# A change to a kernel

A Trainium2 kernel in raw Bass. Each change is traced through the code before it is run; then its result is given, and at the end why.

## The inputs

From the reference program:

~~~python
kernel_name = 'mk_conv_seq_d2_conv_nchw128_r2_345388'
~~~

The reference program's inputs, by name, type and shape:

~~~text
x: float32 [8, 64, 64, 64]
L0_conv_gn_g: float32 [64]
L0_conv_gn_b: float32 [64]
L0_conv_ciw: float32 [64, 64]
L0_conv_cib: float32 [64]
L0_conv_pe: float32 [1000, 64]
L0_conv_ln1g: float32 [64]
L0_conv_ln1b: float32 [64]
L0_conv_wq: float32 [64, 64]
L0_conv_bq: float32 [64]
L0_conv_wk: float32 [64, 64]
L0_conv_bk: float32 [64]
L0_conv_wv: float32 [64, 64]
L0_conv_bv: float32 [64]
L0_conv_win: float32 [192, 64]
L0_conv_bin_: float32 [192]
L0_conv_wout: float32 [64, 64]
L0_conv_bout: float32 [64]
L0_conv_ln2g: float32 [64]
L0_conv_ln2b: float32 [64]
L0_conv_w1: float32 [128, 64]
L0_conv_b1: float32 [128]
L0_conv_w2: float32 [128, 64]
L0_conv_b2: float32 [128]
L0_conv_w3: float32 [64, 128]
L0_conv_b3: float32 [64]
L0_conv_cow: float32 [64, 64]
L0_conv_cob: float32 [64]
L1_conv_w1: float32 [64, 64, 3, 3]
L1_conv_b1: float32 [64]
L1_conv_w2: float32 [64, 64, 3, 3]
L1_conv_b2: float32 [64]
~~~

## The kernel

This version passes the check below. Parts that the changes do not touch are left out, as marked.

~~~python
import concourse.bass as bass
from concourse import mybir
from contextlib import ExitStack
B, C, HW = 8, 64, 64
HEADS = 8
HD = C // HEADS
HID = 2 * C
PIX = HW * HW
TILE = 2 * HW
TILES = PIX // TILE
PAIRS = B // 2
P = 2 * C
SLOTS = HW // 2 + 1
PADW = HW + 2
STEPS = 3
H_STEP = 1.0 / 3.0
TAPS = 3
POOL_I = 3
F32, F32R = mybir.dt.float32, mybir.dt.float32r
ALU, ACT, AX = mybir.AluOpType, mybir.ActivationFunctionType, mybir.AxisListType
K_ID, K_CEN, K_GRP, K_MEAN, K_END = 0, P, 2 * P, 3 * P, 3 * P + 2
def wait(eng, sem, n):
    if isinstance(n, int) and n <= 0:
        return
    eng.wait_ge(sem, n)
def setup_weights(nc, d, s, top):
    with ExitStack() as ctx:
        def sb(name, shape, dt=F32):
            return ctx.enter_context(nc.sbuf_tensor(name, shape, dt))
        def ps(name, shape):
            return ctx.enter_context(nc.psum_tensor(name, shape, F32))
        def sem(name):
            return ctx.enter_context(nc.semaphore(name))
# ... lines 34 to 74 left out
        ident, center = top["consts"][:, K_ID:K_ID + P], top["consts"][:, K_CEN:K_CEN + P]
# ... lines 76 to 101 left out
        def x_pair(p):
            return d["x"][2 * p:2 * p + 2].rearrange("b c h w -> (b c) (h w)")
# ... lines 104 to 106 left out
            def link(ins, name=None):
                n[0] += 1
                ins.then_inc(dve_done, 1)
                dve.wait_ge(dve_done, n[0])
                if name:
                    at[name] = n[0]
# ... lines 113 to 128 left out
            link(dve.tensor_copy(top["cowT"][:, :], pt[1][:, C:2 * C]))
            for k in range(2):
                link(dve.tensor_copy(cowrep[:, k, :], pt[1][0:C, C:2 * C]), "cowT")
# ... lines 132 to 134 left out
            link(dve.tensor_copy(top["w2T"][:, :], pt[2][:, HID:2 * HID]), "w1raw")
# ... lines 136 to 151 left out
            link(dve.tensor_copy(top["w3T"][:, :], pt[1][:, 0:C]))
            dve.wait_ge(pe_done, 9)
            link(dve.tensor_tensor(top["cols"][:, 4:5], pt[2][:, 0:1], top["cols"][:, 4:5], ALU.add))
            link(dve.tensor_tensor(top["cols"][:, 2:3], pt[2][:, 8:9], top["cols"][:, 2:3], ALU.add))
            link(dve.tensor_scalar(top["cols"][:, 8:9], top["cols"][:, 7:8], H_STEP, None, ALU.mult), "small")
# ... lines 157 to 199 left out
        @block.sync
        def _(sp):
            for k, (dst, src) in enumerate(loads):
                if k % 2 == 0:
                    sp.dma_start(dst, src).then_inc(loaded, 16)
            for p in range(PAIRS):
                if p >= 2:
                    sp.wait_ge(dve_done, at[f"x{p - 2}"])
                sp.dma_start(xst[p % 2][:, :], x_pair(p)).then_inc(xin[p % 2], 16)
            sp.wait_ge(dve_done, at["beta"])
            sp.dma_start(top["wcat"][C:C + 1, :, :], beta[:, :]).then_inc(beta_moved, 16)
            sp.wait_ge(beta_moved, 16)
        @block.scalar
        def _(act):
            for k, (dst, src) in enumerate(loads):
                if k % 2 == 1:
                    act.dma_start(dst, src).then_inc(loaded, 16)
        @block.gpsimd
        def _(pool):
            pool.wait_ge(dve_done, at["gvar"])
            pool.tensor_tensor(ga[:, :], gvar[:, :], gexp[:, :], ALU.pow).then_inc(rs_ready, 1)
        @block.tensor
        def _(pe):
            def need(name):
                pe.wait_ge(dve_done, at[name])
            pe.wait_ge(loaded, all_loaded)
            for t in range(3):
                m = pe.transpose(pt[0][0:C, C * t:C * (t + 1)], win[:, t, :], ident[0:C, 0:C])
            m.then_inc(pe_done, 1)
            pe.transpose(pt[1][:, 0:C], wout2[:, :, :].rearrange("p a b -> p (a b)"), ident[0:C, 0:C])
            pe.transpose(pt[1][0:C, 2 * C:2 * C + B], pen[:, :], ident[0:B, 0:B])
            pe.transpose(pt[1][:, C:2 * C], cow2[:, :, :].rearrange("p a b -> p (a b)"),
                         ident[0:C, 0:C]).then_inc(pe_done, 1)
            pe.transpose(pt[2][:, 0:HID], w1n[:, :, :].rearrange("p a b -> p (a b)"), ident)
            pe.transpose(pt[2][:, HID:2 * HID], w2n[:, :, :].rearrange("p a b -> p (a b)"),
                         ident).then_inc(pe_done, 1)
            need("wiT")
            for t in range(3):
                m = pe.matmul(pt[3][0:C, C * t:C * (t + 1)], wqkv[:, t, :], wiT[:, t, :], start=True, stop=True)
            m.then_inc(pe_done, 1)
            need("rq")
            pe.matmul(pt[4][0:C, 0:3 * C], center[0:C, 0:C], rqg[:, :], start=True, stop=True).then_inc(pe_done, 1)
            pe.matmul(pt[5][:, 0:3 * C], reps[:, 0, :], rq[:, :], start=True, stop=False)
            for t in range(3):
                pe.matmul(pt[5][:, C * t:C * (t + 1)], reps[:, 1 + t, :], wiT[:, t, :], start=False, stop=False)
            pe.matmul(pt[5][:, 0:3 * C], ones1[:, :], binr[:, :], start=False, stop=True).then_inc(pe_done, 1)
            need("basis")
            pe.matmul(pt[0][0:C, 0:4 * C], ciw[:, :], basis[:, :], start=True, stop=True).then_inc(pe_done, 1)
            need("cowT")
            pe.matmul(pt[1][:, 0:C], w3n[:, :], top["cowT"][0:C, :], start=True, stop=True).then_inc(pe_done, 1)
            need("w1raw")
            pe.matmul(pt[2][:, 0:1], cowrep[:, :, :].rearrange("p a b -> p (a b)"), vec[:, B3:B3 + 1],
                      start=True, stop=True)
            pe.matmul(pt[2][:, 8:9], w1raw[0:C, :], vec[:, LN2B:LN2B + 1], start=True, stop=True)\
                .then_inc(pe_done, 1)
            for k in range(2):
                need(f"cw{k}")
                if k:
                    need("cwout0")
                for ky in range(TAPS):
                    for kx in range(TAPS):
                        m = pe.transpose(pt[3 + ky][:, C * kx:C * (kx + 1)],
                                         cw2[:, TAPS * ky + kx, :, :].rearrange("p a b -> p (a b)"), ident[0:C, 0:C])
                m.then_inc(pe_done, 1)
            need("means")
            pe.matmul(pt[6][:, 0:PAIRS], group, means[:, :], start=True, stop=True).then_inc(pe_done, 1)
            need("wvar")
            for k, src in enumerate((means, wvar)):
                for e in range(2):
                    m = pe.matmul(pt[7][0:C, B * k + PAIRS * e:B * k + PAIRS * (e + 1)], group[:, C * e:C * (e + 1)],
                                  src[:, :], start=True, stop=True)
            m.then_inc(pe_done, 1)
            need("gb")
            pe.matmul(pt[0][0:C, 0:B], wall[:, 0:C], gb[:, :], start=True, stop=True).then_inc(pe_done, 1)
            need("cvec")
            pe.matmul(pt[1][0:B, 0:4 * C], cvec[:, :], basis[:, :], start=True, stop=True).then_inc(pe_done, 1)
def attention_block(nc, d, top):
    with ExitStack() as ctx:
        def sb(name, shape, dt=F32):
            return ctx.enter_context(nc.sbuf_tensor(name, shape, dt))
        def ps(name, shape):
            return ctx.enter_context(nc.psum_tensor(name, shape, F32))
        def sem(name):
            return ctx.enter_context(nc.semaphore(name))
        N = PAIRS * TILE
        S = B * B * HEADS
        raw = [sb(f"raw{k}", [P, B, 4 * C]) for k in range(2)]
        qkv = [sb(f"qkv{k}", [P, B, 3 * C]) for k in range(2)]
        xr = [sb(f"xr{k}", [P, B, HW]) for k in range(2)]
        prod1 = sb("prod1", [P, HD, S])
        prod2 = sb("prod2", [P, B, B * C])
# ... lines 291 to 294 left out
        var2 = sb("var2", [P, B])
        scoresT = sb("scoresT", [P, 4, P])
        smax = sb("smax", [P, C])
        shifted = sb("shifted", [P, S])
        exps = sb("exps", [P, S])
        den = sb("den", [P, C])
        rden = sb("rden", [P, C])
        attn = sb("attn", [P, S])
        z = sb("z", [P, N])
        z1 = sb("z1", [P, N])
        cen2 = sb("cen2", [P, N])
        sq2 = sb("sq2", [P, N])
        tn2 = sb("tn2", [P, N])
        gel = [sb(f"gel{e}", [P, N]) for e in range(2)]
        gated = [sb(f"gated{e}", [P, N]) for e in range(2)]
        q_ps = [ps(f"q_ps{k}", [P, 2, 4 * C]) for k in range(2)]
        b2 = ps("b2", [P, 512])
        b3 = ps("b3", [P, 512])
        b4 = ps("b4", [P, 512])
        b5 = ps("b5", [P, 512])
        b6 = ps("b6", [P, 512])
        b7 = ps("b7", [P, 512])
        xt_in = [sem("xt_in0"), sem("xt_in1")]
        xr_in = [sem("xr_in0"), sem("xr_in1")]
        qkv_mm, scoresT_mm, scores_mm, av_mm = sem("qkv_mm"), sem("scoresT_mm"), sem("scores_mm"), sem("av_mm")
        z1_mm, cen2_mm, g_mm, var2_mm = sem("z1_mm"), sem("cen2_mm"), sem("g_mm"), sem("var2_mm")
        rstd2_mm, a_mm, out_mm = sem("rstd2_mm"), sem("a_mm"), sem("out_mm")
        raw_out, scoresT_out, z_out, z1_out = sem("raw_out"), sem("scoresT_out"), sem("z_out"), sem("z1_out")
        sq2_out, cen2_out, exp_out, gelu_out = sem("sq2_out"), sem("cen2_out"), sem("exp_out"), sem("gelu_out")
        stats_done, tiny_done, smax_done, shift_done = sem("stats_done"), sem("tiny_done"), sem("smax_done"), sem("shift_done")
        den_done, rden_done, qkv_done, p1_dve = sem("den_done"), sem("rden_done"), sem("qkv_done"), sem("p1_dve")
        p2_dve, tn2_done, gated_done, x_done = sem("p2_dve"), sem("tn2_done"), sem("gated_done"), sem("x_done")
        var2_done = sem("var2_done")
        rstd1_done, rstd2_done, attn_done = sem("rstd1_done"), sem("rstd2_done"), sem("attn_done")
        p1_pool, p2_pool = sem("p1_pool"), sem("p2_pool")
        ident, center = top["consts"][:, K_ID:K_ID + P], top["consts"][:, K_CEN:K_CEN + P]
        cmean = top["consts"][:, K_MEAN:K_MEAN + 2]
        cols = top["cols"]
        ND, NP = B - POOL_I, POOL_I
        x_flat = d["x"].rearrange("b c h w -> c b (h w)")
        x_rows = d["x"].rearrange("b c h w -> c b h w")
        xs = top["xs"]
        def p1_product(eng, k, i):
            v = qkv[k]
            q = v[:, i, 0:C].rearrange("p (e h) -> p e h", h=HEADS).unsqueeze(2).broadcast_to([P, HD, B, HEADS])
            kk = v[:, :, C:2 * C].rearrange("p j (e h) -> p e j h", h=HEADS)
            out = prod1[:, :, C * i:C * (i + 1)].rearrange("p e (j h) -> p e j h", h=HEADS)
            return eng.tensor_tensor(out, q, kk, ALU.mult)
        def p2_product(eng, k, j):
            a = attn[:, :].rearrange("p (i j h) -> p j i h", i=B, j=B)[:, j].unsqueeze(3).broadcast_to([P, B, HEADS, HD])
            v = qkv[k][:, j, 2 * C:3 * C].rearrange("p (h e) -> p h e", h=HEADS).unsqueeze(1).broadcast_to([P, B, HEADS, HD])
            out = prod2[:, j, :].rearrange("p (i h e) -> p i h e", i=B, h=HEADS)
            return eng.tensor_tensor(out, a, v, ALU.mult)
        def pe_qkv(pe, t, k, g):
            if g == 0:
                pe.wait_ge(xt_in[k], 16 * ((t - k) // 2 + 1) if isinstance(t, int) else (t - k) * 8 + 16)
            wait(pe, raw_out, 4 * t + g - 1)
            for e in range(2):
                m = pe.matmul(q_ps[g % 2][:, e, :], top["xt"][k][:, 2 * g + e, :], top["wcat"][:, 2 * g + e, :],
                              start=True, stop=True)
            m.then_inc(qkv_mm, 1)
        def pe_scores_t(pe, t):
            wait(pe, p1_dve, ND * (t + 1))
            wait(pe, p1_pool, NP * (t + 1))
            wait(pe, tn2_done, t - 1)
            for blk in range(4):
                for e in range(HD):
                    m = pe.matmul(b2[:, P * blk:P * (blk + 1)], prod1[:, e, P * blk:P * (blk + 1)], ident,
                                  start=(e == 0), stop=(e == HD - 1), is_transpose=True)
            m.then_inc(scoresT_mm, 1)
        def pe_scores(pe, t):
            wait(pe, scoresT_out, t + 1)
            wait(pe, shift_done, t)
            for blk in range(4):
                m = pe.transpose(b3[:, P * blk:P * (blk + 1)], scoresT[:, blk, :], ident)
            m.then_inc(scores_mm, 1)
        def pe_av(pe, t):
            wait(pe, p2_dve, ND * (t + 1))
            wait(pe, p2_pool, NP * (t + 1))
            wait(pe, gated_done, 2 * t - 1)
            for p in range(PAIRS):
                for j in range(B):
                    m = pe.matmul(b4[:, TILE * p:TILE * (p + 1)], prod2[:, j, P * p:P * (p + 1)], ident,
                                  start=(j == 0), stop=(j == B - 1), is_transpose=True)
            m.then_inc(av_mm, 1)
        def pe_z1(pe, t, k):
            wait(pe, z_out, t + 1)
            wait(pe, x_done, 4 * t)
            pe.matmul(b5[:, :], top["woutT"][:, :], z[:, :], start=True, stop=False)
            for p in range(PAIRS):
                m = pe.matmul(b5[:, TILE * p:TILE * (p + 1)], traw[k][:, 2 * p:2 * p + 2, :], ident,
                              start=False, stop=(p == PAIRS - 1), is_transpose=True)
            m.then_inc(z1_mm, 1)
        traw = [sb(f"traw{k}", [P, B, C]) for k in range(2)]
        def pe_center(pe, t):
            wait(pe, z1_out, t + 1)
            pe.matmul(b4[:, :], center, z1[:, :], start=True, stop=True).then_inc(cen2_mm, 1)
        def pe_g(pe, t, e):
            if e == 0:
                wait(pe, gated_done, 2 * t)
            half = slice(C * e, C * e + C)
            pe.matmul((b6, b7)[e][:, :], top["w2T"][half, :], z1[half, :], start=True, stop=True).then_inc(g_mm, 1)
        def pe_var2(pe, t):
            wait(pe, sq2_out, t + 1)
            for p in range(PAIRS):
                m = pe.matmul(b2[:, 2 * p:2 * p + 2], sq2[:, TILE * p:TILE * (p + 1)], cmean, start=True, stop=True)
            m.then_inc(var2_mm, 1)
        def pe_rstd2(pe, t):
            wait(pe, rrep_done, t + 1)
            for p in range(PAIRS):
                m = pe.transpose(b2[:, TILE * p:TILE * (p + 1)],
                                 rrep[:, 2 * p:2 * p + 2, :].rearrange("p a b -> p (a b)"), ident)
            m.then_inc(rstd2_mm, 1)
        rrep = sb("rrep", [P, B, C])
        rrep_done = sem("rrep_done")
        def pe_a(pe, t, e):
            if e == 0:
                wait(pe, tn2_done, t + 1)
            wait(pe, gelu_out, 2 * t + e + 1)
            half = slice(C * e, C * e + C)
            pe.matmul((b4, b6)[e][:, :], top["w1T"][half, :], tn2[half, :], start=True, stop=True).then_inc(a_mm, 1)
        def rows(ap, r):
            return ap.rearrange("p (q r w) -> p r q w", q=PAIRS, r=2)[:, r]
        def pe_cow(pe, t, e):
            half = slice(C * e, C * e + C)
            for r in range(2):
                dst = slice(C * (1 - r), C * (1 - r) + C)
                pe.matmul((b5, b7)[e][dst, 0:PAIRS * HW], top["cowT"][half, :], rows(z1[half, :], r),
                          start=True, stop=False)
        def pe_out(pe, t, e):
            wait(pe, gated_done, 2 * t + e + 1)
            for r in range(2):
                dst = slice(C * (1 - r), C * (1 - r) + C)
                m = pe.matmul((b5, b7)[e][dst, 0:PAIRS * HW], top["w3T"][:, :], rows(gated[e][:, :], r),
                              start=False, stop=True)
            m.then_inc(out_mm, 1)
        def act_raw(act, t, k, g):
            wait(act, qkv_mm, 4 * t + g + 1)
            if g == 0:
                wait(act, z1_mm, t - 1)
                wait(act, qkv_done, B * (t - 1))
            act.activation(traw[k][:, 2 * g:2 * g + 2, :], q_ps[g % 2][:, :, 0:C], ACT.Identity)
            act.activation(raw[k][:, 2 * g:2 * g + 2, C:4 * C], q_ps[g % 2][:, :, C:4 * C], ACT.Identity)\
                .then_inc(raw_out, 1)
        def act_scores_t(act, t):
            wait(act, scoresT_mm, t + 1)
            wait(act, scores_mm, t)
            act.activation(scoresT[:, :, :].rearrange("p a b -> p (a b)"), b2[:, :], ACT.Identity).then_inc(scoresT_out, 1)
        def act_z(act, t):
            wait(act, av_mm, t + 1)
            wait(act, z1_mm, t)
            act.activation(z[:, :], b4[:, :], ACT.Identity).then_inc(z_out, 1)
        def act_z1(act, t):
            wait(act, z1_mm, t + 1)
            act.activation(z1[:, :], b5[:, :], ACT.Identity, bias=cols[:, 1:2]).then_inc(z1_out, 1)
        def act_center(act, t):
            wait(act, cen2_mm, t + 1)
            wait(act, var2_mm, t)
            wait(act, tn2_done, t)
            act.activation(sq2[:, :], b4[:, :], ACT.Square).then_inc(sq2_out, 1)
            act.activation(cen2[:, :], b4[:, :], ACT.Identity).then_inc(cen2_out, 1)
        def act_exp(act, t):
            wait(act, shift_done, t + 1)
            wait(act, attn_done, t)
            wait(act, den_done, t)
            act.activation(exps[:, :], shifted[:, :], ACT.Exp, scale=float(HD) ** -0.5).then_inc(exp_out, 1)
        def act_gelu(act, t, e):
            wait(act, g_mm, 2 * t + e + 1)
            wait(act, gated_done, 2 * t + e - 1)
            act.activation(gel[e][:, :], (b6, b7)[e][:, :], ACT.Gelu, bias=cols[:, 3:4]).then_inc(gelu_out, 1)
        def dve_softmax_max(dve, t):
            wait(dve, scores_mm, t + 1)
            wait(dve, shift_done, t)
            view = b3[:, :].rearrange("p (i j h) -> p i h j", i=B, j=B)
            dve.tensor_reduce(smax[:, :].rearrange("p (i h) -> p i h", i=B), view, AX.X, ALU.max).then_inc(smax_done, 1)
            wait(dve, smax_done, t + 1)
            wait(dve, exp_out, t)
            top_of = smax[:, :].rearrange("p (i h) -> p i h", i=B).unsqueeze(2).broadcast_to([P, B, B, HEADS])
            dve.tensor_tensor(shifted[:, :].rearrange("p (i j h) -> p i j h", i=B, j=B),
                              b3[:, :].rearrange("p (i j h) -> p i j h", i=B, j=B), top_of, ALU.subtract)\
                .then_inc(shift_done, 1)
        def dve_softmax_sum(dve, t):
            wait(dve, exp_out, t + 1)
            wait(dve, rden_done, t)
            dve.tensor_reduce(den[:, :].rearrange("p (i h) -> p i h", i=B),
                              exps[:, :].rearrange("p (i j h) -> p i h j", i=B, j=B), AX.X, ALU.add).then_inc(den_done, 1)
            wait(dve, den_done, t + 1)
            wait(dve, attn_done, t)
            dve.reciprocal(rden[:, :], den[:, :]).then_inc(rden_done, 1)
        def dve_stats(dve, t, k, g):
            wait(dve, raw_out, 4 * t + g + 1)
            if g == 0:
                wait(dve, tiny_done, 5 * t)
            for i in (2 * g, 2 * g + 1):
                dve.bn_stats(st1[:, i, :], traw[k][:, i, :]).then_inc(stats_done, 1)
        def dve_var1(dve, t):
            wait(dve, stats_done, B * (t + 1))
            wait(dve, rstd1_done, t)
            dve.tensor_tensor(tiny[:, 0, :], st1[:, :, 1], st1[:, :, 4], ALU.subtract).then_inc(tiny_done, 1)
            dve.tensor_tensor(tiny[:, 1, :], st1[:, :, 2], st1[:, :, 5], ALU.add).then_inc(tiny_done, 1)
            wait(dve, tiny_done, 5 * t + 2)
            dve.scalar_tensor_tensor(tiny[:, 2, :], tiny[:, 0, :], C / 4.0, tiny[:, 0, :], ALU.mult, ALU.mult)\
                .then_inc(tiny_done, 1)
            wait(dve, tiny_done, 5 * t + 3)
            dve.tensor_tensor(tiny[:, 2, :], tiny[:, 2, :], tiny[:, 1, :], ALU.add).then_inc(tiny_done, 1)
            wait(dve, tiny_done, 5 * t + 4)
            dve.tensor_scalar(tiny[:, 3, :], tiny[:, 2, :], 1.0 / C, 1e-5, ALU.mult, ALU.add).then_inc(tiny_done, 1)
        def dve_qkv(dve, t, k):
            wait(dve, rstd1_done, t + 1)
            wait(dve, p2_pool, NP * (t - 1))
            wait(dve, p2_dve, ND * (t - 1))
            for i in range(B):
                dve.scalar_tensor_tensor(qkv[k][:, i, :], raw[k][:, i, C:4 * C], rstd1[:, i:i + 1], top["brep"][:, :],
                                         ALU.mult, ALU.add).then_inc(qkv_done, 1)
        def dve_p1(dve, t, k):
            wait(dve, qkv_done, B * (t + 1))
            wait(dve, scoresT_mm, t)
            for i in range(ND):
                p1_product(dve, k, i).then_inc(p1_dve, 1)
        def dve_rrep(dve, t):
            wait(dve, rstd2_done, t + 1)
            wait(dve, rstd2_mm, t)
            dve.tensor_scalar(rrep[:, :, :], rstd2[:, :].unsqueeze(2).broadcast_to([P, B, C]), 1.0, None, ALU.mult)\
                .then_inc(rrep_done, 1)
        def dve_p2(dve, t, k, js):
            wait(dve, attn_done, t + 1)
            wait(dve, av_mm, t)
            for j in js:
                p2_product(dve, k, j).then_inc(p2_dve, 1)
        def dve_var2(dve, t):
            wait(dve, var2_mm, t + 1)
            wait(dve, rstd2_done, t)
            dve.tensor_scalar(var2[:, :], b2[:, 0:B], 1e-5, None, ALU.add).then_inc(var2_done, 1)
        def dve_tn2(dve, t):
            wait(dve, rstd2_mm, t + 1)
            wait(dve, cen2_out, t + 1)
            wait(dve, a_mm, 2 * t)
            dve.tensor_tensor(tn2[:, :], b2[:, :], cen2[:, :], ALU.mult).then_inc(tn2_done, 1)
        def dve_gated(dve, t, e):
            wait(dve, a_mm, 2 * t + e + 1)
            wait(dve, gelu_out, 2 * t + e + 1)
            wait(dve, out_mm, 2 * t + e - 1)
            dve.scalar_tensor_tensor(gated[e][:, :], (b4, b6)[e][:, :], cols[:, 2:3], gel[e][:, :], ALU.add, ALU.mult)\
                .then_inc(gated_done, 1)
        def dve_x(dve, t, k):
            if isinstance(t, int):
                dve.wait_ge(xr_in[k], 32 * ((t - k) // 2 + 1))
            else:
                dve.wait_ge(xr_in[k], (t - k) * 16 + 32)
            for e in range(2):
                wait(dve, out_mm, 2 * t + e + 1)
                for r in range(2):
                    half = slice(C * (1 - r), C * (1 - r) + C)
                    dve.scalar_tensor_tensor(
                        xs[half, e::2, bass.ds(t + r, 1), :].rearrange("p q s w -> p q (s w)"),
                        (b5, b7)[e][half, 0:PAIRS * HW].rearrange("p (q w) -> p q w", q=PAIRS),
                        cols[half, 4:5], xr[k][half, e::2, :], ALU.add, ALU.add).then_inc(x_done, 1)
        def pool_rstd1(pool, t):
            wait(pool, tiny_done, 5 * t + 5)
            wait(pool, qkv_done, B * t)
            pool.tensor_tensor(rstd1[:, :], tiny[:, 3, :], top["half"][:, :], ALU.pow).then_inc(rstd1_done, 1)
        def pool_attn(pool, t):
            wait(pool, rden_done, t + 1)
            wait(pool, p2_dve, ND * t)
            wait(pool, p2_pool, NP * t)
            r = rden[:, :].rearrange("p (i h) -> p i h", i=B).unsqueeze(2).broadcast_to([P, B, B, HEADS])
            pool.tensor_tensor(attn[:, :].rearrange("p (i j h) -> p i j h", i=B, j=B),
                               exps[:, :].rearrange("p (i j h) -> p i j h", i=B, j=B), r, ALU.mult).then_inc(attn_done, 1)
        def pool_p2(pool, t, k, js):
            wait(pool, attn_done, t + 1)
            wait(pool, av_mm, t)
            for j in js:
                p2_product(pool, k, j).then_inc(p2_pool, 1)
        def pool_rstd2(pool, t):
            wait(pool, var2_done, t + 1)
            wait(pool, rrep_done, t)
            pool.tensor_tensor(rstd2[:, :], var2[:, :], top["half"][:, :], ALU.pow).then_inc(rstd2_done, 1)
        def pool_p1(pool, t, k):
            wait(pool, qkv_done, B * (t + 1))
            wait(pool, scoresT_mm, t)
            for i in range(ND, B):
                p1_product(pool, k, i).then_inc(p1_pool, 1)
        def sp_xt(sp, t, k):
            wait(sp, qkv_mm, 4 * (t - 1))
            src = x_flat[:, :, bass.ds(t * TILE, TILE)]
            sp.dma_start(top["xt"][k][0:C, :, :], src).then_inc(xt_in[k], 16)
        def sp_xr(sp, t, k):
            wait(sp, x_done, 4 * (t - 1))
            for r in range(2):
                half = slice(C * (1 - r), C * (1 - r) + C)
                sp.dma_start(xr[k][half, :, :],
                             x_rows[:, :, bass.ds(2 * t + r, 1), :].rearrange("c b r w -> c b (r w)")).then_inc(xr_in[k], 16)
        def pe_iteration(pe, t, k, fin, mid, new):
            if fin:
                pe_av(pe, t)
            if mid:
                pe_scores_t(pe, t + 1)
            if fin:
                pe_z1(pe, t, k)
            if mid:
                pe_scores(pe, t + 1)
            if new:
                for g in range(3):
                    pe_qkv(pe, t + 2, k, g)
            if fin:
                pe_center(pe, t)
            if new:
                pe_qkv(pe, t + 2, k, 3)
            if fin:
                pe_g(pe, t, 0)
                pe_var2(pe, t)
                pe_g(pe, t, 1)
                pe_cow(pe, t, 0)
                pe_rstd2(pe, t)
                pe_a(pe, t, 0)
                pe_a(pe, t, 1)
                pe_cow(pe, t, 1)
                pe_out(pe, t, 0)
                pe_out(pe, t, 1)
        def act_iteration(act, t, k, fin, mid, new):
            if fin:
                act_z(act, t)
            if mid:
                act_scores_t(act, t + 1)
            if fin:
                act_z1(act, t)
            if new:
                act_raw(act, t + 2, k, 0)
                act_raw(act, t + 2, k, 1)
            if mid:
                act_exp(act, t + 1)
            if fin:
                act_center(act, t)
            if new:
                act_raw(act, t + 2, k, 2)
                act_raw(act, t + 2, k, 3)
            if fin:
                act_gelu(act, t, 0)
                act_gelu(act, t, 1)
        def dve_iteration(dve, t, k, fin, mid, new):
            if mid:
                dve_softmax_max(dve, t + 1)
            if new:
                dve_stats(dve, t + 2, k, 0)
                dve_stats(dve, t + 2, k, 1)
            if mid:
                dve_softmax_sum(dve, t + 1)
            if new:
                dve_stats(dve, t + 2, k, 2)
                dve_stats(dve, t + 2, k, 3)
                dve_var1(dve, t + 2)
            if fin:
                dve_var2(dve, t)
            if mid:
                dve_p2(dve, t + 1, 1 - k, range(0, 2))
            if fin:
                dve_rrep(dve, t)
            if mid:
                dve_p2(dve, t + 1, 1 - k, range(2, ND))
            if fin:
                dve_tn2(dve, t)
            if new:
                dve_qkv(dve, t + 2, k)
            if fin:
                dve_gated(dve, t, 0)
                dve_gated(dve, t, 1)
            if new:
                dve_p1(dve, t + 2, k)
            if fin:
                dve_x(dve, t, k)
        def pool_iteration(pool, t, k, fin, mid, new):
            if mid:
                pool_attn(pool, t + 1)
            if new:
                pool_rstd1(pool, t + 2)
            if fin:
                pool_rstd2(pool, t)
            if mid:
                pool_p2(pool, t + 1, 1 - k, range(ND, B))
            if new:
                pool_p1(pool, t + 2, k)
        def sp_iteration(sp, t, k, fin, mid, new):
            if new:
                if not isinstance(t, int) or t + 4 < TILES:
                    sp_xt(sp, t + 4, k)
                sp_xr(sp, t + 2, k)
        def run(eng, iteration):
            for t in range(-2, 2):
                iteration(eng, t, t % 2, t >= 0, t >= -1, True)
            with eng.Fori(1, TILES // 2 - 2) as pair:
                for k in range(2):
                    iteration(eng, pair * 2 + k, k, True, True, True)
            for t in range(TILES - 4, TILES):
                iteration(eng, t, t % 2, True, t + 1 < TILES, t + 2 < TILES)
        block = ctx.enter_context(nc.Block())
        @block.tensor
        def _(pe):
            run(pe, pe_iteration)
        @block.scalar
        def _(act):
            run(act, act_iteration)
        @block.vector
        def _(dve):
            run(dve, dve_iteration)
        @block.gpsimd
        def _(pool):
            run(pool, pool_iteration)
        @block.sync
        def _(sp):
            sp_xt(sp, 0, 0)
            sp_xt(sp, 1, 1)
            run(sp, sp_iteration)
def conv_steps(nc, d, top):
    with ExitStack() as ctx:
        def sb(name, shape, dt=F32):
            return ctx.enter_context(nc.sbuf_tensor(name, shape, dt))
        def sem(name):
            return ctx.enter_context(nc.semaphore(name))
        xs, cols = top["xs"], top["cols"]
        a_hi, a_lo = (sb(n, [P, SLOTS, PADW], F32R) for n in ("a_hi", "a_lo"))
        m_hi, m_lo = (sb(n, [P, SLOTS + 1, PADW], F32R) for n in ("m_hi", "m_lo"))
        RING = 3
        evac = [sb(f"evac{k}", [P, 8, HW]) for k in range(RING)]
        result = sb("result", [P, SLOTS, HW])
        banks = [ctx.enter_context(nc.psum_tensor(f"conv{k}", [P, 8, HW], F32)) for k in range(8)]
        zeroed, conv_mm, evac_out, split_x, split_m = sem("zeroed"), sem("conv_mm"), sem("evac_out"), sem("split_x"), sem("split_m")
        x_added, hi_done, result_done, stored = sem("x_added"), sem("hi_done"), sem("result_done"), sem("stored")
        QA = [(8 * q, 8) for q in range(4)] + [(SLOTS - 1, 1)]
        QM = [(8 * q, 8) for q in range(4)]
        PER_STEP = len(QA) + len(QM)
        PER_IMAGE = STEPS * PER_STEP
        tiles = [(s, c, q) for s in range(STEPS) for c in range(2) for q in range(len((QM, QA)[c]))]
        NA, NM = len(QA), len(QM)
        def bank_free(n):
            before = [k for k in range(n) if k % 8 == n % 8]
            return before[-1] + 1 if before else [k for k in range(PER_IMAGE) if k % 8 == n % 8][-1] + 1 - PER_IMAGE
        def pe_image(pe, img, first):
            for n, (s, c, q) in enumerate(tiles):
                base = img * PER_IMAGE
                need = bank_free(n)
                if not (first and need <= 0):
                    pe.wait_ge(evac_out, base + need)
                if c == 0:
# ... lines 738 to 751 left out
                m.then_inc(conv_mm, 1)
        def act_image(act, img, first):
            for n, (s, c, q) in enumerate(tiles):
                act.wait_ge(conv_mm, img * PER_IMAGE + n + 1)
                s0, cnt = (QM, QA)[c][q]
                if not (first and n < RING):
                    act.wait_ge(*freed(img, n))
                if c == 0:
                    act.activation(evac[n % RING][:, 0:cnt, :], banks[n % 8][:, 0:cnt, :], ACT.Relu,
                                   bias=cols[:, 6:7]).then_inc(evac_out, 1)
                else:
                    act.activation(evac[n % RING][:, 0:cnt, :], banks[n % 8][:, 0:cnt, :], ACT.Identity,
                                   bias=cols[:, 8:9], scale=H_STEP).then_inc(evac_out, 1)
        def freed(img, n):
            k = n - RING
            back = 0 if k >= 0 else 1
            s, c, q = tiles[k % PER_IMAGE]
            if c == 0:
                return split_m, (img * (NM * STEPS)) + (NM * s + q + 1 - back * NM * STEPS)
            return x_added, (img * (XA * STEPS)) + (XA * s + adds(q + 1) - back * XA * STEPS)
        XA = NA + 1
        def adds(q):
            return q + 1 if q else 0
        def split(dve, src, hi, lo, img, count, what):
            dve.tensor_scalar(hi, src, 1.0, None, ALU.mult).then_inc(hi_done, 1)
            dve.wait_ge(hi_done, count)
            dve.tensor_tensor(lo, src, hi.bitcast(F32), ALU.subtract).then_inc(what, 1)
        HI = (NA + NM) * STEPS
        def x_of(img, s0, cnt):
            return xs[:, bass.ds(img, 1), s0:s0 + cnt, :].rearrange("p b s w -> p (b s) w")
        def first_split(dve, img, n0):
            for q, (s0, cnt) in enumerate(QA):
                split(dve, x_of(img, s0, cnt), a_hi[:, s0:s0 + cnt, 1:1 + HW], a_lo[:, s0:s0 + cnt, 1:1 + HW],
                      img, img * HI + (n0 + q + 1), split_x)
        def dve_image(dve, img, last):
            h = NA
            x_adds = 0
            for n, (s, c, q) in enumerate(tiles):
# ... lines 790 to 804 left out
                for part, p0, pc in parts:
                    x_adds += 1
                    xv = xs[part, bass.ds(img, 1), p0:p0 + pc, :].rearrange("p b s w -> p (b s) w")
                    dve.tensor_tensor(xv, xv, evac[n % RING][part, p0 - s0:p0 - s0 + pc, :], ALU.add).then_inc(x_added, 1)
                dve.wait_ge(x_added, img * (XA * STEPS) + x_adds)
                if s < STEPS - 1:
# ... lines 811 to 819 left out
        STORED = 16 * 2 * NM
        def sp_image(sp, img):
            for q in range(NM):
                sp.wait_ge(result_done, img * NA + q + 2)
                s0 = 8 * q
                sp.dma_start(out[bass.ds(img, 1), 0, :, s0:s0 + 8, :].rearrange("b c p w -> (b c) p w"),
                             result[C:P, s0:s0 + 8, :]).then_inc(stored, 16)
                sp.dma_start(out[bass.ds(img, 1), 1, :, s0:s0 + 8, :].rearrange("b c p w -> (b c) p w"),
                             result[0:C, s0 + 1:s0 + 9, :]).then_inc(stored, 16)
        block = ctx.enter_context(nc.Block())
        @block.tensor
        def _(pe):
            pe.wait_ge(zeroed, 6)
            pe_image(pe, 0, True)
            with pe.Fori(1, B) as img:
                pe_image(pe, img, False)
        @block.scalar
        def _(act):
            act_image(act, 0, True)
            with act.Fori(1, B) as img:
                act_image(act, img, False)
        @block.vector
        def _(dve):
            for t in (a_hi, a_lo, m_hi, m_lo):
                dve.memset(t[:, :, :].bitcast(F32), 0.0).then_inc(zeroed, 1)
            dve.memset(xs[0:C, :, 0, :], 0.0).then_inc(zeroed, 1)
            dve.memset(xs[C:P, :, SLOTS - 1, :], 0.0).then_inc(zeroed, 1)
            dve.wait_ge(zeroed, 6)
            first_split(dve, 0, 0)
            dve_image(dve, 0, False)
            with dve.Fori(1, B - 1) as img:
                dve_image(dve, img, False)
            dve_image(dve, B - 1, True)
        @block.sync
        def _(sp):
            with sp.Fori(0, B) as img:
                sp_image(sp, img)
            sp.wait_ge(stored, STORED * B)
def program(nc, d):
    with ExitStack() as ctx:
        def sb(name, shape, dt=F32):
            return ctx.enter_context(nc.sbuf_tensor(name, shape, dt))
        top = {
            "consts": sb("consts", [P, K_END]),
            "cols": sb("cols", [P, 9]),
            "half": sb("half", [P, B]),
            "xt": [sb(f"xt{k}", [C + 1, B, TILE]) for k in range(2)],
            "wcat": sb("wcat", [C + 1, B, 4 * C]),
# ... lines 868 to 877 left out
_INS = ["x"] + ["L0_conv_" + n for n in (
    "gn_g gn_b ciw cib pe ln1g ln1b wq bq wk bk wv bv win bin_ wout bout ln2g ln2b w1 b1 w2 b2 w3 b3 cow cob").split()] \
    + ["L1_conv_" + n for n in "w1 b1 w2 b2".split()]
def kernel(**inputs):
# ... lines 882 to 888 left out
        half = slice(C * k, C * k + C)
# ... lines 890 to 895 left out
    for name in _INS:
        a = np.ascontiguousarray(inputs[name])
        arrays[f"in_{name}"] = a
        d[name] = nc.dram_tensor(f"in_{name}", a.shape, mb.dt.from_np(a.dtype), kind="ExternalInput").ap()
    arrays["in_consts"] = consts
    d["consts"] = nc.dram_tensor("in_consts", consts.shape, mb.dt.float32, kind="ExternalInput").ap()
    d["out"] = nc.dram_tensor("out_y", (B, C, HW, HW), mb.dt.float32, kind="ExternalOutput").ap()
# ... lines 903 to 906 left out
~~~

## The check

Each version is built for the chip and then run in the instruction-level simulator with its race detector on. The run must end, and the outputs must be finite and agree with the reference within bounds. A version can fail by a data race, a semaphore race, a deadlock, NaN or inf, wrong values, a read of memory that it has not written, or a refusal by the build. The simulator fills memory that was never written with NaN and refuses most reads of bytes that still belong to an earlier tile.

## Change 1, to the kernel above

~~~diff
--- before.py
+++ after.py
@@ -301,7 +301,7 @@
         rden = sb("rden", [P, C])
         attn = sb("attn", [P, S])
         z = sb("z", [P, N])
-        z1 = sb("z1", [P, N])
+        z1 = [sb(f"z1_{k}", [P, N]) for k in range(2)]
         cen2 = sb("cen2", [P, N])
         sq2 = sb("sq2", [P, N])
         tn2 = sb("tn2", [P, N])
@@ -365,13 +365,14 @@
         def pe_scores(pe, t):
             wait(pe, scoresT_out, t + 1)
             wait(pe, shift_done, t)
+            wait(pe, gelu_out, 2 * (t - 1))
             for blk in range(4):
                 m = pe.transpose(b3[:, P * blk:P * (blk + 1)], scoresT[:, blk, :], ident)
             m.then_inc(scores_mm, 1)
         def pe_av(pe, t):
             wait(pe, p2_dve, ND * (t + 1))
             wait(pe, p2_pool, NP * (t + 1))
-            wait(pe, gated_done, 2 * t - 1)
+            wait(pe, gated_done, 2 * t - 3)
             for p in range(PAIRS):
                 for j in range(B):
                     m = pe.matmul(b4[:, TILE * p:TILE * (p + 1)], prod2[:, j, P * p:P * (p + 1)], ident,
@@ -379,28 +380,32 @@
             m.then_inc(av_mm, 1)
         def pe_z1(pe, t, k):
             wait(pe, z_out, t + 1)
-            wait(pe, x_done, 4 * t)
+            wait(pe, x_done, 4 * (t - 1))
             pe.matmul(b5[:, :], top["woutT"][:, :], z[:, :], start=True, stop=False)
             for p in range(PAIRS):
                 m = pe.matmul(b5[:, TILE * p:TILE * (p + 1)], traw[k][:, 2 * p:2 * p + 2, :], ident,
                               start=False, stop=(p == PAIRS - 1), is_transpose=True)
             m.then_inc(z1_mm, 1)
         traw = [sb(f"traw{k}", [P, B, C]) for k in range(2)]
-        def pe_center(pe, t):
+        def pe_center(pe, t, k):
             wait(pe, z1_out, t + 1)
-            pe.matmul(b4[:, :], center, z1[:, :], start=True, stop=True).then_inc(cen2_mm, 1)
-        def pe_g(pe, t, e):
+            pe.matmul(b4[:, :], center, z1[k][:, :], start=True, stop=True).then_inc(cen2_mm, 1)
+        def pe_g(pe, t, k, e):
             if e == 0:
                 wait(pe, gated_done, 2 * t)
+            else:
+                wait(pe, shift_done, min(t + 2, TILES) if isinstance(t, int) else t + 2)
             half = slice(C * e, C * e + C)
-            pe.matmul((b6, b7)[e][:, :], top["w2T"][half, :], z1[half, :], start=True, stop=True).then_inc(g_mm, 1)
+            pe.matmul((b6, b3)[e][:, :], top["w2T"][half, :], z1[k][half, :], start=True, stop=True).then_inc(g_mm, 1)
         def pe_var2(pe, t):
             wait(pe, sq2_out, t + 1)
+            wait(pe, tn2_done, t)
             for p in range(PAIRS):
                 m = pe.matmul(b2[:, 2 * p:2 * p + 2], sq2[:, TILE * p:TILE * (p + 1)], cmean, start=True, stop=True)
             m.then_inc(var2_mm, 1)
         def pe_rstd2(pe, t):
             wait(pe, rrep_done, t + 1)
+            wait(pe, var2_done, t + 1)
             for p in range(PAIRS):
                 m = pe.transpose(b2[:, TILE * p:TILE * (p + 1)],
                                  rrep[:, 2 * p:2 * p + 2, :].rearrange("p a b -> p (a b)"), ident)
@@ -410,23 +415,24 @@
         def pe_a(pe, t, e):
             if e == 0:
                 wait(pe, tn2_done, t + 1)
-            wait(pe, gelu_out, 2 * t + e + 1)
+                wait(pe, cen2_out, t + 2)
+            else:
+                wait(pe, gelu_out, 2 * t + 1)
+                wait(pe, x_done, 4 * t)
             half = slice(C * e, C * e + C)
             pe.matmul((b4, b6)[e][:, :], top["w1T"][half, :], tn2[half, :], start=True, stop=True).then_inc(a_mm, 1)
         def rows(ap, r):
             return ap.rearrange("p (q r w) -> p r q w", q=PAIRS, r=2)[:, r]
-        def pe_cow(pe, t, e):
+        def out_of(e, r):
+            return (b5, b7)[e][C * (1 - r):C * (1 - r) + C, 0:PAIRS * HW]
+        def pe_cow(pe, t, k, e):
             half = slice(C * e, C * e + C)
             for r in range(2):
-                dst = slice(C * (1 - r), C * (1 - r) + C)
-                pe.matmul((b5, b7)[e][dst, 0:PAIRS * HW], top["cowT"][half, :], rows(z1[half, :], r),
-                          start=True, stop=False)
+                pe.matmul(out_of(e, r), top["cowT"][half, :], rows(z1[k][half, :], r), start=True, stop=False)
         def pe_out(pe, t, e):
             wait(pe, gated_done, 2 * t + e + 1)
             for r in range(2):
-                dst = slice(C * (1 - r), C * (1 - r) + C)
-                m = pe.matmul((b5, b7)[e][dst, 0:PAIRS * HW], top["w3T"][:, :], rows(gated[e][:, :], r),
-                              start=False, stop=True)
+                m = pe.matmul(out_of(e, r), top["w3T"][:, :], rows(gated[e][:, :], r), start=False, stop=True)
             m.then_inc(out_mm, 1)
         def act_raw(act, t, k, g):
             wait(act, qkv_mm, 4 * t + g + 1)
@@ -444,9 +450,9 @@
             wait(act, av_mm, t + 1)
             wait(act, z1_mm, t)
             act.activation(z[:, :], b4[:, :], ACT.Identity).then_inc(z_out, 1)
-        def act_z1(act, t):
+        def act_z1(act, t, k):
             wait(act, z1_mm, t + 1)
-            act.activation(z1[:, :], b5[:, :], ACT.Identity, bias=cols[:, 1:2]).then_inc(z1_out, 1)
+            act.activation(z1[k][:, :], b5[:, :], ACT.Identity, bias=cols[:, 1:2]).then_inc(z1_out, 1)
         def act_center(act, t):
             wait(act, cen2_mm, t + 1)
             wait(act, var2_mm, t)
@@ -461,7 +467,7 @@
         def act_gelu(act, t, e):
             wait(act, g_mm, 2 * t + e + 1)
             wait(act, gated_done, 2 * t + e - 1)
-            act.activation(gel[e][:, :], (b6, b7)[e][:, :], ACT.Gelu, bias=cols[:, 3:4]).then_inc(gelu_out, 1)
+            act.activation(gel[e][:, :], (b6, b3)[e][:, :], ACT.Gelu, bias=cols[:, 3:4]).then_inc(gelu_out, 1)
         def dve_softmax_max(dve, t):
             wait(dve, scores_mm, t + 1)
             wait(dve, shift_done, t)
@@ -506,10 +512,10 @@
             for i in range(B):
                 dve.scalar_tensor_tensor(qkv[k][:, i, :], raw[k][:, i, C:4 * C], rstd1[:, i:i + 1], top["brep"][:, :],
                                          ALU.mult, ALU.add).then_inc(qkv_done, 1)
-        def dve_p1(dve, t, k):
+        def dve_p1(dve, t, k, images):
             wait(dve, qkv_done, B * (t + 1))
             wait(dve, scoresT_mm, t)
-            for i in range(ND):
+            for i in images:
                 p1_product(dve, k, i).then_inc(p1_dve, 1)
         def dve_rrep(dve, t):
             wait(dve, rstd2_done, t + 1)
@@ -547,8 +553,8 @@
                     half = slice(C * (1 - r), C * (1 - r) + C)
                     dve.scalar_tensor_tensor(
                         xs[half, e::2, bass.ds(t + r, 1), :].rearrange("p q s w -> p q (s w)"),
-                        (b5, b7)[e][half, 0:PAIRS * HW].rearrange("p (q w) -> p q w", q=PAIRS),
-                        cols[half, 4:5], xr[k][half, e::2, :], ALU.add, ALU.add).then_inc(x_done, 1)
+                        out_of(e, r).rearrange("p (q w) -> p q w", q=PAIRS), cols[half, 4:5], xr[k][half, e::2, :],
+                        ALU.add, ALU.add).then_inc(x_done, 1)
         def pool_rstd1(pool, t):
             wait(pool, tiny_done, 5 * t + 5)
             wait(pool, qkv_done, B * t)
@@ -584,54 +590,66 @@
                 half = slice(C * (1 - r), C * (1 - r) + C)
                 sp.dma_start(xr[k][half, :, :],
                              x_rows[:, :, bass.ds(2 * t + r, 1), :].rearrange("c b r w -> c b (r w)")).then_inc(xr_in[k], 16)
-        def pe_iteration(pe, t, k, fin, mid, new):
-            if fin:
+        def pe_iteration(pe, t, k, new, mid, cur, old):
+            if cur:
                 pe_av(pe, t)
+            if old:
+                pe_rstd2(pe, t - 1)
+            if cur:
+                pe_z1(pe, t, k)
             if mid:
                 pe_scores_t(pe, t + 1)
-            if fin:
-                pe_z1(pe, t, k)
+            if new:
+                pe_qkv(pe, t + 2, k, 0)
             if mid:
                 pe_scores(pe, t + 1)
             if new:
-                for g in range(3):
-                    pe_qkv(pe, t + 2, k, g)
-            if fin:
-                pe_center(pe, t)
+                pe_qkv(pe, t + 2, k, 1)
+                pe_qkv(pe, t + 2, k, 2)
+            if cur:
+                pe_center(pe, t, k)
             if new:
                 pe_qkv(pe, t + 2, k, 3)
-            if fin:
-                pe_g(pe, t, 0)
+            if old:
+                pe_a(pe, t - 1, 0)
+                pe_a(pe, t - 1, 1)
+                pe_cow(pe, t - 1, 1 - k, 0)
+                pe_cow(pe, t - 1, 1 - k, 1)
+                pe_out(pe, t - 1, 0)
+                pe_out(pe, t - 1, 1)
+            if cur:
+                pe_g(pe, t, k, 0)
                 pe_var2(pe, t)
-                pe_g(pe, t, 1)
-                pe_cow(pe, t, 0)
-                pe_rstd2(pe, t)
-                pe_a(pe, t, 0)
-                pe_a(pe, t, 1)
-                pe_cow(pe, t, 1)
-                pe_out(pe, t, 0)
-                pe_out(pe, t, 1)
-        def act_iteration(act, t, k, fin, mid, new):
-            if fin:
+                pe_g(pe, t, k, 1)
+        def act_iteration(act, t, k, new, mid, cur, old):
+            if cur:
                 act_z(act, t)
+                act_z1(act, t, k)
             if mid:
                 act_scores_t(act, t + 1)
-            if fin:
-                act_z1(act, t)
             if new:
                 act_raw(act, t + 2, k, 0)
+            if mid:
+                act_exp(act, t + 1)
+            if new:
                 act_raw(act, t + 2, k, 1)
-            if mid:
-                act_exp(act, t + 1)
-            if fin:
+                act_raw(act, t + 2, k, 2)
+            if cur:
                 act_center(act, t)
             if new:
-                act_raw(act, t + 2, k, 2)
                 act_raw(act, t + 2, k, 3)
-            if fin:
+            if cur:
                 act_gelu(act, t, 0)
                 act_gelu(act, t, 1)
-        def dve_iteration(dve, t, k, fin, mid, new):
+        def dve_iteration(dve, t, k, new, mid, cur, old):
+            if mid:
+                dve_p1(dve, t + 1, 1 - k, range(0, 2))
+            if old:
+                dve_rrep(dve, t - 1)
+            if mid:
+                dve_p1(dve, t + 1, 1 - k, range(2, ND))
+            if old:
+                dve_tn2(dve, t - 1)
             if mid:
                 dve_softmax_max(dve, t + 1)
             if new:
@@ -643,49 +661,49 @@
                 dve_stats(dve, t + 2, k, 2)
                 dve_stats(dve, t + 2, k, 3)
                 dve_var1(dve, t + 2)
-            if fin:
-                dve_var2(dve, t)
             if mid:
                 dve_p2(dve, t + 1, 1 - k, range(0, 2))
-            if fin:
-                dve_rrep(dve, t)
-            if mid:
-                dve_p2(dve, t + 1, 1 - k, range(2, ND))
-            if fin:
-                dve_tn2(dve, t)
+            if old:
+                dve_gated(dve, t - 1, 0)
+            if mid:
+                dve_p2(dve, t + 1, 1 - k, range(2, 4))
+            if old:
+                dve_gated(dve, t - 1, 1)
+            if mid:
+                dve_p2(dve, t + 1, 1 - k, range(4, ND))
             if new:
                 dve_qkv(dve, t + 2, k)
-            if fin:
-                dve_gated(dve, t, 0)
-                dve_gated(dve, t, 1)
-            if new:
-                dve_p1(dve, t + 2, k)
-            if fin:
-                dve_x(dve, t, k)
-        def pool_iteration(pool, t, k, fin, mid, new):
-            if mid:
+            if old:
+                dve_x(dve, t - 1, 1 - k)
+            if cur:
+                dve_var2(dve, t)
+        def pool_iteration(pool, t, k, new, mid, cur, old):
+            if old:
+                pool_rstd2(pool, t - 1)
+            if mid:
+                pool_p1(pool, t + 1, 1 - k)
                 pool_attn(pool, t + 1)
             if new:
                 pool_rstd1(pool, t + 2)
-            if fin:
-                pool_rstd2(pool, t)
             if mid:
                 pool_p2(pool, t + 1, 1 - k, range(ND, B))
-            if new:
-                pool_p1(pool, t + 2, k)
-        def sp_iteration(sp, t, k, fin, mid, new):
-            if new:
-                if not isinstance(t, int) or t + 4 < TILES:
-                    sp_xt(sp, t + 4, k)
-                sp_xr(sp, t + 2, k)
+        def sp_iteration(sp, t, k, new, mid, cur, old):
+            if not isinstance(t, int) or t + 4 < TILES:
+                sp_xt(sp, t + 4, k)
+            if mid:
+                sp_xr(sp, t + 1, 1 - k)
         def run(eng, iteration):
-            for t in range(-2, 2):
-                iteration(eng, t, t % 2, t >= 0, t >= -1, True)
-            with eng.Fori(1, TILES // 2 - 2) as pair:
+            def peeled(t):
+                exists = [0 <= u < TILES for u in (t + 2, t + 1, t, t - 1)]
+                iteration(eng, t, t % 2, *exists)
+            first, last = 4, TILES - 4
+            for t in range(-2, first):
+                peeled(t)
+            with eng.Fori(first // 2, last // 2) as pair:
                 for k in range(2):
-                    iteration(eng, pair * 2 + k, k, True, True, True)
-            for t in range(TILES - 4, TILES):
-                iteration(eng, t, t % 2, True, t + 1 < TILES, t + 2 < TILES)
+                    iteration(eng, pair * 2 + k, k, True, True, True, True)
+            for t in range(last, TILES + 1):
+                peeled(t)
         block = ctx.enter_context(nc.Block())
         @block.tensor
         def _(pe):
~~~

### Trace

1. The diff, hunk by hunk.
   - `z1` becomes two SBUF buffers of [128, 512] fp32, adding 2 KiB per partition.
   - `pe_scores` gains a `gelu_out` wait (bank b3). `pe_av` waits for `gated_done` 2t-3 (b4). `pe_z1` waits for `x_done` 4(t-1) (b5).
   - `pe_center`, `pe_g` and `pe_cow` take k. `pe_g` e=1 moves from b7 to b3 and waits for `shift_done` with a `min`.
   - `pe_var2` gains `tn2_done` and `pe_rstd2` gains `var2_done` (b2).
   - `pe_a` e=0 gains `cen2_out` t+2. For e=1 it waits for `gelu_out` 2t+1 and `x_done` 4t (b4, b6).
   - `out_of` names the b5/b7 halves. `act_z1` and `act_gelu` follow the renamed buffers. `dve_p1` takes a range, and `dve_x` uses `out_of`.
   - All `*_iteration` functions are reordered so that the back half of tile t-1 runs in trip t. `run` peels -2..3, loops pairs 2..13, and peels 28..32. SP now loads xr(t+1).

2. Constants: PIX = 4096 and TILE = 128, so TILES = 32. `for t in range(last, TILES + 1)` runs t = 28..32. At t = 32 `exists` is [False, False, False, True], so only the `old` work, tile 31, remains.

3. b4. Does av(t) overwrite an unread a? The order is av(t), center(t), a(t-1,0), av(t+1). av(t+1) waits for `gated_done` 2t-1, and gated(t-1,0) is increment 2(t-1)+1 = 2t-1. center(t) waits for `z1_out` t+1, which follows the ACT read of b4 by z(t), itself signalled in `z_out`. a(t-1,0) needs both ACT reads of center(t); `wait(pe, cen2_out, t + 2)` called with t-1 asks for t+1, which is center(t). In a middle trip t = 10 that is 11, and `act_center(act, 10)` delivers 11. Memory order in b4 closes.

4. b3. g(t,1) must follow both softmax reads of tile t+1, and `shift_done` t+2 counts them. At t = 31 the `min` gives 32, the final total. scores(t+1) asks for `gelu_out` 2t, which is gelu(t-1,1), the last reader of b3. At t = 10 that is 20, supplied in trip 9. No conflict.

5. b2. The order is rstd2(t-1), scoresT(t+1), var2(t). rstd2(t-1) waits for `var2_done` t, the read of the previous var2. scoresT(t+1) waits for `tn2_done` t, which is tn2(t-1). var2(t) waits for `sq2_out` t+1, and ACT issues `act_center` after `act_scores_t`; the Trainium skill gives ScalarE a strict FIFO, and `pe_scores` has also waited for `scoresT_out`. Each handover has a counted wait.

6. b5, b6 and b7. z1(t) on b5 waits for `x_done` 4(t-1), all four increments of each tile through t-2. cow(t-1,0) comes after center(t), which waited for the ACT read of b5. cow(t-1,1) on b7 follows the `x_done` 4(t-1) wait in a(t-1,1), covering x(t-2). On b6, a(t-1,1) waits for `gelu_out` 2(t-1)+1, and g(t,0) waits for `gated_done` 2t. Each cow/out accumulation has start on cow and stop on out, with no other start in that bank and partition half between them.

7. SBUF reuse. act_z1(t) overwrites z1[k], last read by cow(t-2) in PE trip t-1. Its `z1_mm` t+1 wait names a matmul later in PE order, and the Trainium skill says matmuls complete in program order, so those reads have ended. traw[k] is rewritten only after `z1_mm` t+1. xr(t+1) waits for `x_done` 4t, so x(t-1), the prior user of that buffer, has finished. prod1 is guarded by `scoresT_mm`, prod2 by `av_mm`, and cen2 by `tn2_done`. Growth of 2 KiB is small.

8. Does the middle trip block itself? DVE trip t starts with p1(t+1), which needs qkv from trip t-1 and `scoresT_mm` t+1 from PE trip t-1. rrep(t-1) needs pool rstd2(t-1), which needs var2(t-1) at the end of DVE trip t-1. PE rstd2, z1, scoresT and scores then proceed. ACT center(t) follows raw 2, and `pe_center` precedes the `pe_qkv` g=3 that feeds raw 3. stats 2 and 3 follow, and a(t-1,0) finds its `cen2_out` from center(t). DVE gated(t-1,0) then finds its `a_mm`. Steady trips flow.

9. First trips. t = -2 has only `new`, and t = -1 adds tile 0's p1 and softmax. t = 0 has no `old`, and waits at or below zero are skipped by `wait`. t = 1 runs a(0,0), asking for `cen2_out` 2, which center(1) supplies. In the loop with pair = 2, k = 0, t is 4; x(3) waits on xr_in[1] for (3-1)*16+32 = 64, two tiles of 32, which is right.

10. Last trips. At t = 31, a(30,0) asks for `cen2_out` 32, and center(31) supplies 32. At t = 32 `pe_a(pe, t - 1, 0)` is called with 31, and `wait(pe, cen2_out, t + 2)` asks for 33. Is there a 33rd increment? The only `.then_inc(cen2_out, 1)` is in `act_center`, called under `if cur`, for t = 0..31: 32 increments. At t = 32 `cur` is false, so ACT issues nothing. The integer 33 is positive, so `wait` does emit it. Unlike `shift_done` in `pe_g`, this wait has no `min`.

11. Consequences. PE stops before a(31,0), so `a_mm` stays at 62. DVE has done rrep(31) and tn2(31), then waits in gated(31,0) for `a_mm` 63. No engine can raise `cen2_out`, so the stall is permanent on every schedule.

12. Left-out lines include parts of dve_image, kernel, pe_image and program; the attention functions that use this semaphore are printed. The bank and buffer handovers traced before the tail hold, so no race is expected ahead of it. The certain fault is the unreachable `cen2_out` 33 in the epilogue; the forecast is a deadlock.

Verdict before the run: it deadlocks (chance of passing: 3 in 100).

### Result

The version deadlocked.

~~~text
DeadlockException: Deadlock detected!
simulate(): machine quiescent with 9 timeline(s) still parked — deadlock:
  The program has branches, so an instruction said to be still to come may never run.
  Core 0: PE is stuck at I-1785 (Matmult, kernel.py:423): cen2_out (Sem127) is 32 and must be >= 33. Everything found on this core that adds to it has run; ACT I-2207 (Activation, kernel.py:461) is the last in program order.
  Core 0: PL is stuck at I-3601 (EventSemaphore, just after kernel.py:577): barrier_Pool_Activation_PE_DVE_SP_gather (Sem96) is 2 and must be >= 4. SP I-5778 (Drain) would add 1, but comes 27 instructions after I-3599, where SP is stuck; 5 more instructions would add to it.
  Core 0: ACT is stuck at I-3593 (EventSemaphore, just before kernel.py:778): barrier_Pool_Activation_PE_DVE_SP_release (Sem97) is 0 and must be >= 1. PL I-3602 (EventSemaphore) would add 4, but comes 1 instruction after I-3601, where PL is stuck; 1 more instruction would add to it.
  Core 0: DVE is stuck at I-3236 (EventSemaphore, just before kernel.py:543): a_mm (Sem120) is 62 and must be >= 63. PE I-1785 (Matmult, kernel.py:423) would add 1, but PE is stuck at it; 1 more instruction would add to it.
  Core 0: SP is stuck at I-3599 (EventSemaphore, just after kernel.py:591): barrier_Pool_Activation_PE_DVE_SP_release (Sem97) is 0 and must be >= 1. PL I-3602 (EventSemaphore) would add 4, but comes 1 instruction after I-3601, where PL is stuck; 1 more instruction would add to it.
~~~

## Trying a fix

Step 10 found this fault. The message confirms it: PE at the `pe_a` matmul sees `cen2_out` at 32 and needs 33, while DVE needs `a_mm` 63. The repair must cap only this request at `TILES`, as `pe_g` already caps `shift_done`.

~~~diff
--- before.py
+++ after.py
@@ -416,5 +416,5 @@
             if e == 0:
                 wait(pe, tn2_done, t + 1)
-                wait(pe, cen2_out, t + 2)
+                wait(pe, cen2_out, min(t + 2, TILES) if isinstance(t, int) else t + 2)
             else:
                 wait(pe, gelu_out, 2 * t + 1)
~~~

For tile 31 the wait becomes 32, which `act_center` for tile 31 supplies; no later center writes b4, so that handover stays guarded. Loop waits are unchanged. The remaining tail asks for `gelu_out` 63, `x_done` 124, `gated_done` 64 and `out_mm` 64, all reachable. No memory is added. The main risk is a race that the deadlock hid, but the printed handovers count out. Chance of passing: 91 in 100.

The patched version passed the check.

The run confirms that the fault was the unreachable count and that the tail now drains; the patched version was not run on a chip. It cures the fault and gives up no overlap. "The repair must cap only this request" is too strong: omitting the wait for tile 31 would also do, since its `tn2_done` 32 already follows `cen2_out` 32. The other t + 2 wait, on `shift_done`, already has its cap.

## Why change 1 failed

The rule comes from the code and the message: a wait must not ask for more than the program's increments can supply. Before the change, `pe_a` waited for `gelu_out` 2t + e + 1, an increment of its own tile, which every tile supplies. ACT issues those gelus after its reads of b4 for that tile.

A chip would hang too, since by the code no engine can supply the 33rd increment; not run.

The trace in hindsight. The forecast was right. Step 10 decided it. The counts in step 11 agree with the message: tiles 0..30 give 2 × 31 = 62.

PE's arrival at tile 31 bears out steps 8 and 9 on progress through the earlier trips, and the patched version, which passed, keeps the same order and the same bank handovers. Step 12 sets aside the partly left-out functions; the verdict did not rest on them.

To carry over. When a stage of a software pipeline waits on a later tile's work, whether or not the stage was moved, evaluate that wait's threshold in the last trip that runs the stage and compare it with the total number of increments the semaphore ever gets.
